# A change to a kernel

A Trainium2 kernel in raw Bass for eight cores. Each change is traced through the code before it is run; then its result is given, and at the end why.

## The inputs

From the reference program:

~~~python
kernel_name = 'mk_adaln_d1_jaxref_1024_43c8be'
def setup_inputs(seed: int = 0):
    np.random.seed(seed)
    _w = jnp.asarray
    def _L0_attn_setup():
        import jax, jax.numpy as jnp
        import numpy as np
        D_MODEL, N_HEADS, N_KV, HEAD_DIM, D_LAT = (1024, 8, 2, 128, 32)
        N_REP = N_HEADS // N_KV
        B, T = (2, 2048)
        key = jax.random.key(seed)
        ks = jax.random.split(key, 8)
        s = lambda fan_in: 1.0 / np.sqrt(fan_in)
        return {'x': jax.random.normal(ks[0], (B, T, D_MODEL), jnp.float32), 'wq': jax.random.normal(ks[1], (D_MODEL, N_HEADS * HEAD_DIM), jnp.float32) * s(D_MODEL), 'wk_down': jax.random.normal(ks[2], (D_MODEL, N_KV * D_LAT), jnp.float32) * s(D_MODEL), 'wv_down': jax.random.normal(ks[3], (D_MODEL, N_KV * D_LAT), jnp.float32) * s(D_MODEL), 'wk_up': jax.random.normal(ks[4], (D_LAT, HEAD_DIM), jnp.float32) * s(D_LAT), 'wv_up': jax.random.normal(ks[5], (D_LAT, HEAD_DIM), jnp.float32) * s(D_LAT), 'wo': jax.random.normal(ks[6], (N_HEADS * HEAD_DIM, D_MODEL), jnp.float32) * s(N_HEADS * HEAD_DIM)}
    _L0_attn_in = _L0_attn_setup()
    def _L0_ffn_setup():
        import jax, jax.numpy as jnp
        import numpy as np
        TOP_K = 2
        key = jax.random.key(seed)
        ks = jax.random.split(key, 8)
        B, T, D, H, E = (2, 2048, 1024, 512, 8)
        s = 1.0 / np.sqrt(D)
        return {'x': jax.random.normal(ks[0], (B, T, D), dtype=jnp.float32), 'W_g': jax.random.normal(ks[1], (D, E), dtype=jnp.float32) * s, 'W_gate': jax.random.normal(ks[2], (E, D, H), dtype=jnp.float32) * s, 'W_up': jax.random.normal(ks[3], (E, D, H), dtype=jnp.float32) * s, 'W_down': jax.random.normal(ks[4], (E, H, D), dtype=jnp.float32) * (1.0 / np.sqrt(H)), 'W_shared_gate': jax.random.normal(ks[5], (D, H), dtype=jnp.float32) * s, 'W_shared_up': jax.random.normal(ks[6], (D, H), dtype=jnp.float32) * s, 'W_shared_down': jax.random.normal(ks[7], (H, D), dtype=jnp.float32) * (1.0 / np.sqrt(H))}
    _L0_ffn_in = _L0_ffn_setup()
    _L0_c = _w((lambda *s: np.random.randn(*s).astype(np.float32) * 0.05)(8, 1024))
    _L0_wmod = _w((lambda *s: np.random.randn(*s).astype(np.float32) * 0.05)(1024, 6 * 1024) * (1024 ** -0.5))
    _d = {
        "L0_attn_x": _L0_attn_in["x"],
        "L0_attn_wq": _L0_attn_in["wq"],
        "L0_attn_wk_down": _L0_attn_in["wk_down"],
        "L0_attn_wv_down": _L0_attn_in["wv_down"],
        "L0_attn_wk_up": _L0_attn_in["wk_up"],
        "L0_attn_wv_up": _L0_attn_in["wv_up"],
        "L0_attn_wo": _L0_attn_in["wo"],
        "L0_ffn_W_g": _L0_ffn_in["W_g"],
        "L0_ffn_W_gate": _L0_ffn_in["W_gate"],
        "L0_ffn_W_up": _L0_ffn_in["W_up"],
        "L0_ffn_W_down": _L0_ffn_in["W_down"],
        "L0_ffn_W_shared_gate": _L0_ffn_in["W_shared_gate"],
        "L0_ffn_W_shared_up": _L0_ffn_in["W_shared_up"],
        "L0_ffn_W_shared_down": _L0_ffn_in["W_shared_down"],
        "L0_c": _L0_c,
        "L0_wmod": _L0_wmod,
    }
    _x0 = _d["L0_attn_x"]
    _d["L0_attn_x"] = jax.random.normal(jax.random.fold_in(jax.random.key(seed), 1), (8, 2048, 1024), dtype=_x0.dtype)
    del _x0
    return _d
~~~

## The kernel

This version passes the check below. Parts that the changes do not touch are left out, as marked.

~~~python
import numpy as np
import ml_dtypes
from contextlib import ExitStack
import concourse.bass as bass
import concourse.mybir as mybir
from concourse.bass_utils import run_bass_kernel_spmd
F32 = mybir.dt.float32
BF16 = mybir.dt.bfloat16
AX = mybir.AxisListType.X
ALU = mybir.AluOpType
ACT = mybir.ActivationFunctionType
T = 2048
D = 1024
NQT = T // 128
NDC = D // 128
LAT = 32
E = 8
# ... lines 18 to 22 left out
MCOL = (0, 1, 2, 4, 3, 5)
# ... lines 24 to 39 left out
def prep_rows(c):
    s = [("st", i) for i in range(4 * c, 4 * c + 4)] + [("rs", c)]
    return s + [("n1", i) for i in range(4 * c, 4 * c + 4)]
def prep_turn(c):
    return [("tr", c, q) for q in range(4)]
def prep_project(c):
    s = [("pj", c, 4, k) for k in range(4)] + [("k2", c)]
    s += [("pj", c, 0, k) for k in range(4)] + [("pj", c, 1, k) for k in range(4)] + [("kn", c)]
    s += [("pj", c, 2, k) for k in range(4)] + [("pj", c, 3, k) for k in range(4)] + [("q2", c)]
    s += [("pj", c, 5, k) for k in range(4)] + [("qn", c)]
    return s
def post(i):
    ahead = [("ldx", i + 2)] if i + 2 < NT else []
    return [ahead + [("out", i, 0), ("out", i, 1)], [("stat", i)], [("n", i)], [("xr", i)], [("rt", i)]]
def post_run(tiles):
    s = []
    for step in range(2 * len(tiles) + 5):
        for n, i in enumerate(tiles):
            k = step - 2 * n
            if 0 <= k < 5:
                s += post(i)[k]
    return s
def spread(units, pieces):
    s, k = [], 0
    for n, u in enumerate(units):
        s.append(u)
        upto = len(pieces) * (n + 1) // len(units)
        s += pieces[k:upto]
        k = upto
    return s
def weave(main, extra):
    s, k = [], 0
    for n, x in enumerate(main):
        s.append(x)
        is_open = x[0] == "pj" and x[2] < 5 and x[3] < 3
        while k < len(extra) * (n + 1) // len(main) and not (is_open and extra[k][0] in ("mr", "wo")):
            s.append(extra[k])
            k += 1
    return s + extra[k:]
def with_weights(s, w):
    return spread(s, w) if w else s
def loads(pages, experts):
    return [("w", e, k) for k in pages for e in experts if not (e == E and k >= 16)]
def attention(c):
    s = []
    for u in range(units_to(c), units_to(c + 1)):
        s.append(("u", u))
        for back in (3,):
            v = u - back
            if v >= 0 and UNITS[v][2] == 4 * UNITS[v][0] + 3:
                s.append(("nz", UNITS[v][0], UNITS[v][1]))
    return s
def merge(units, pieces):
    heads = []
    for x in units:
        if x[0] == "u":
            heads.append([x])
        else:
            heads[-1].append(x)
# ... lines 99 to 105 left out
SLOT = {t: t % 4 if t < 12 else t % 2 for t in range(NT)}
EARLIER = {t: [b for b in range(t) if SLOT[b] == SLOT[t]] for t in range(NT)}
USES = [sum(SLOT[t] == k for t in range(NT)) for k in range(4)]
def shared_tile(t):
    s = [("g", t)]
    if t:
        s.append(("at", t - 1))
    s.append(("u2", t))
    if t + 1 < NT:
        s.append(("xt", t + 1))
    if t:
        s.append(("dn", t - 1))
    if t + 3 < NT:
        s.append(("lh", t + 3))
    if 2 < t + 2 < 14:
        s.append(("ly", t + 2))
    if t in (13, 14):
        s.append(("ly", t + 1))
    return s
def routed_tile(t):
    s = []
    if t + 2 < NT + NR:
        s.append(("gat", t + 2))
    s += [("g", t), ("at", t - 1), ("u2", t)]
    if t + 1 < NT + NR:
        s.append(("xt", t + 1))
    s.append(("dn", t - 1))
    return s
# ... lines 134 to 141 stand in the diff
            s.append(("wqt", dc))
        if dc:
            s.append(("wqf", dc - 1))
    s += [("mc", 0)] + [("ma", 1, k) for k in range(8)] + [("mc", 1)]
# ... lines 146 to 161 stand in the diff
    f = weave(f, w) + loads((12, 13), UPP)
    s += merge(attention(3), f)
    s += [("pv", NU - 2), ("pv", NU - 1), ("nz", 3, 3), ("tail", 0)]
    s += [("lh", 0), ("lh", 1), ("lh", 2), ("ly", 0), ("ly", 1), ("ly", 2)]
    rest = {n: [] for n in range(-1, NT)}
    for n, i in enumerate(range(12, 16)):
        for k in range(5):
            rest[n - 1 + (k + 1) // 2 if k else n - 1] += post(i)[k]
    s += rest[-1]
    s.append(("xt", 0))
    early = loads((20, 21, 22, 4, 5), UPP)
    late = loads((7, 9, 10, 11, 18, 19, 8, 23, 1, 2, 3), UPP)
# ... lines 174 to 195 stand in the diff
        s += routed_tile(t)
        if t > NT:
            s += last[:2]
            del last[:2]
    s += [("at", NT + NR - 1), ("dn", NT + NR - 1)]
    return s
def banks(sched):
    rings = ((0, 1, 2, 3, 4, 5, 6, 7), (6, 7), (2, 3))
    phase, n, at = 0, 0, {}
    for x in sched:
        if x[0] in ("u", "tail"):
            new = 1 if x[0] == "u" else 2
            if new != phase:
                phase, n = new, 0
        if x[0] in ("wup", "wqt", "wqf", "mc", "mr", "wo", "tr", "kn", "qn", "out", "xr", "rt") or (x[0] == "pj" and x[3] == 0):
            at[x] = rings[phase][n % len(rings[phase])]
            n += 1
            if x[0] == "pj":
# ... lines 214 to 216 left out
def build_program():
    nc = bass.Bass("TRN2", target_bir_lowering=False, dynamic_dma_scratch_size=8192)
    dx = nc.dram_tensor("x", [T, D], F32, kind="ExternalInput")
    dwq = nc.dram_tensor("wq", [D, D], F32, kind="ExternalInput")
    dwkd = nc.dram_tensor("wk_down", [D, 64], F32, kind="ExternalInput")
    dwvd = nc.dram_tensor("wv_down", [D, 64], F32, kind="ExternalInput")
# ... lines 223 to 225 left out
    dwg = nc.dram_tensor("w_g", [D, E], F32, kind="ExternalInput")
# ... lines 227 to 232 left out
    dc_in = nc.dram_tensor("c_row", [D], F32, kind="ExternalInput")
    dwmod = nc.dram_tensor("wmod", [D, 6 * D], F32, kind="ExternalInput")
# ... lines 235 to 256 left out
    with ctx:
        def sb(name, shape, dt):
            return nc.alloc_sbuf_tensor(name, shape, dt)
        def sem(name):
            return ctx.enter_context(nc.semaphore(name))
# ... lines 262 to 267 left out
        def high(name, shape, dt, page, off=0):
            return at(name, shape, dt, 8192 * page + 4096 + off)
        wm = low("wm", [128, 8, 2 * D], F32, 0)
# ... lines 271 to 275 left out
        ones32 = high("ones32", [128, 128], F32, 3, 2048)
        wupT = high("wupT", [128, 2, 32], BF16, 3, 2560)
        k2 = high("k2", [128, 512], BF16, 3, 2688)
        wq_aug = [high("wq_aug%d" % h, [128, 4, 4, 128], BF16, 4 + h) for h in range(2)]
        xTr = [high("xTr%d" % k, [128, NDC, 128], BF16, 4, 2048 * k) for k in range(2)]
        h2o = high("h2o", [128, 2, D], BF16, 5)
        acc = [high("acc%d" % m, [128, D], F32, pg) for m, pg in enumerate((6, 17, 6, 14, 6, 14))]
        z_sb = [high("z_sb%d" % k, [128, T], BF16, 7 + k) for k in range(2)]
        wkv_bf = high("wkv_bf", [128, NDC, 128], BF16, 9)
        wv_bf = high("wv_bf", [128, NDC, 64], BF16, 9, 2048)
        ident32 = high("ident32", [128, 128], F32, 9, 3072)
        masked = high("masked", [128, 128], BF16, 9, 3584)
        ob = high("ob", [128, 5, 8], BF16, 9, 3840)
        c_sb = high("c_sb", [128, 8], F32, 9, 3936)
        c_si32 = high("c_si32", [128, 8], F32, 9, 3968)
        sa_col = high("sa_col", [128, 8], F32, 9, 4000)
        ca_col = high("ca_col", [128, 8], F32, 9, 4032)
        knm = high("knm", [8, 2, 4], F32, 9, 4064)
        wqT = high("wqT", [128, 2, 8, 128], BF16, 10)
        wo_pk = high("wo_pk", [128, 2, D], BF16, 10)
        wq_in = high("wq_in", [128, 4, 4 * D], BF16, 11)
        q2 = high("q2", [128, 4, 512], BF16, 11)
        lnt = high("lnt", [128, D], F32, 11)
# ... lines 299 to 304 stand in the diff
        ca1 = high("ca1", [128, D], F32, 22)
        sab = high("sab", [128, D], BF16, 23)
        lg = high("lg", [128, NT, E], F32, 23, 2048)
        wg_bf = high("wg_bf", [128, NDC, 8], BF16, 23, 2560)
        st_bn = high("st_bn", [128, 2, 2, 6], F32, 23, 2688)
        st_mv = high("st_mv", [128, NT, 2], F32, 23, 2784)
        st_l = high("st_l", [128, NQT, 4], F32, 23, 3040)
        r_map = [high("r_map%d" % k, [128, 8, NV, NR], BF16, pg) for k, pg in enumerate((7, 9, 10, 11))]
        r_col = [high("r_col%d" % k, [128, NT, 128], BF16, 18 + k) for k in range(2)]
        r_p = high("r_p", [128, NT, E], F32, 23)
        r_s1 = high("r_s1", [128, NT, E], F32, 23, 512)
        r_s2 = high("r_s2", [128, NT, E], F32, 23, 1024)
        r_v = high("r_v", [128, NT, E], F32, 23, 1536)
# ... lines 318 to 321 left out
        identb = at("identb", [128, 128], BF16, 198656)
# ... lines 323 to 331 left out
        xT = [at("xT%d" % k, [128, NDC, 128], BF16, 204544 + 2048 * k) for k in range(2)]
# ... lines 333 to 352 left out
        r_ex = high("r_ex", [128, 3, NR], F32, 8, 3168)
        nb = at("nb", [128, 4, D], BF16, 212736)
        pT = at("pT", [128, 4, 2, 512], BF16, 200448)
        h_rows = [xg[:, 0, :], xg[:, 1, :]] + [high("h_rows%d" % k, [128, D], BF16, 1, 2048 * (k - 2))[:, :] for k in (2, 3)]
        y_rows = [yb[:, 0, :], yb[:, 1, :]] + [high("y_rows%d" % k, [128, D], F32, k)[:, :] for k in (2, 3)]
        nln = at("nln", [8, 512], F32, 208640)
        bbf = at("bbf", [8, 512], BF16, 210688)
        rl = at("rl", [128, 512], F32, 208640)
        rr = at("rr", [128, 512], F32, 210688)
        sp = [ctx.enter_context(nc.psum_tensor("sp%d" % i, [128, 2, 512], F32)) for i in range(2)]
        ps = [sp[i // 2][:, i % 2, :] for i in range(4)]
        ps += [ctx.enter_context(nc.psum_tensor("ps%d" % i, [128, 512], F32))[:, :] for i in range(4, 8)]
        psb = [p.bitcast(BF16) for p in ps]
# ... lines 366 to 372 stand in the diff
        d_xw = [sem("d_xw%d" % k) for k in range(NX)]
        d_x1 = [sem("d_x1%d" % k) for k in range(NX)]
        d_h2w = [sem("d_h2w%d" % k) for k in range(2)]
        d_hg = [sem("d_hg%d" % k) for k in range(4)]
        d_yl = [sem("d_yl%d" % k) for k in range(4)]
        d_y = [sem("d_y%d" % k) for k in range(4)]
        d_xg = [sem("d_xg%d" % k) for k in range(2)]
        d_wsd = [sem("d_wsd%d" % k) for k in range(2)]
        d_ws, d_w7 = sem("d_ws"), sem("d_w7")
        d_wm = [sem("d_w_" + m) for m in ("gate", "up", "down")]
        d_sc = [sem("d_sc%d" % k) for k in range(2)]
        p_mod, p_wup = sem("p_mod"), sem("p_wup")
        p_wqt, p_wqm, p_wo, p_tr = sem("p_wqt"), sem("p_wqm"), sem("p_wo"), sem("p_tr")
        p_proj, p_nrm = sem("p_proj"), sem("p_nrm")
        p_s, p_pv, p_out = sem("p_s"), sem("p_pv"), sem("p_out")
        p_xr, p_rt, p_rank, p_map = sem("p_xr"), sem("p_rt"), sem("p_rank"), sem("p_map")
        p_xt, p_g, p_u, p_at, p_dn = sem("p_xt"), sem("p_g"), sem("p_u"), sem("p_at"), sem("p_dn")
        v_self, v_init = sem("v_self"), sem("v_init")
# ... lines 391 to 397 stand in the diff
        v_act, v_y = sem("v_act"), sem("v_y")
        a_c, a_n1, a_hT = sem("a_c"), sem("a_n1"), sem("a_hT")
        a_wqT, a_wq, a_proj, a_bd = sem("a_wqT"), sem("a_wq"), sem("a_proj"), sem("a_bd")
        a_exp, a_ln, a_rd, a_rexp, a_silu = sem("a_exp"), sem("a_ln"), sem("a_rd"), sem("a_rexp"), sem("a_silu")
        a_xt, a_aT, a_hot = sem("a_xt"), sem("a_aT"), sem("a_hot")
        g_rs1, g_rstd, g_n1 = sem("g_rs1"), sem("g_rstd"), sem("g_n1")
        g_wsd, g_part = sem("g_wsd"), sem("g_part")
        SCHED = schedule()
        XB = banks(SCHED)
        def n1_done(i):
            return (a_n1, i + 1) if i < 4 else (g_n1, i - 3)
        def hT_at(dc, lo, w):
            c, o = lo // 512, 512 * (dc % 4) + lo % 512
            return hT[:, 2 * c + dc // 4, o:o + w]
        PROJ_DONE = {}
        for c in range(4):
            for n_, r in enumerate((4, 0, 2)):
                PROJ_DONE[(c, r)] = (a_proj, 3 * c + n_ + 1)
            for n_, r in enumerate((1, 3, 5)):
                PROJ_DONE[(c, r)] = (v_proj, 3 * c + n_ + 1)
        PRO = {4: 1, 0: 2, 1: 3, 2: 4, 3: 5, 5: 6}
# ... lines 419 to 429 stand in the diff
                        sync.wait_ge(*n1_done(i - NXR))
                    sync.dma_start(out=xr[:, i % NXR, 0:D], in_=dx[128 * i:128 * (i + 1), :]).then_inc(d_x[i % NXR], 16)
                def load_wsd(n):
                    if n == 0:
                        sync.wait_ge(p_wqt, 8)
                        sync.wait_ge(v_row, 8)
                    if n >= 2:
                        sync.wait_ge(g_wsd, n - 1)
                    c, dch = n // 2, n % 2
                    sync.dma_start(out=wsd_in[n % 2][:], in_=dwsd[128 * c:128 * (c + 1), 512 * dch:512 * (dch + 1)]
                                   ).then_inc(d_wsd[n % 2], 16)
                def load_x(i):
                    if i == 0:
# ... lines 443 to 450 left out
                def store_h2(i):
                    sync.wait_ge(v_h2, i + 1)
                    sync.dma_start(out=d_h2[128 * i:128 * (i + 1), :], in_=h2o[:, i % 2, :]).then_inc(d_h2w[i % 2], 16)
# ... lines 454 to 477 left out
                for item in SCHED:
                    kind, n = item[0], item[1]
                    if kind == "ml":
                        load_mod(n)
                    elif kind == "lx":
# ... lines 483 to 485 left out
                    elif kind == "ldx":
                        load_x(n)
                    elif kind == "stat":
                        store_x1(n)
                    elif kind == "n":
                        store_h2(n)
                    elif kind == "lh":
                        load_h2(n)
                    elif kind == "ly":
                        load_y(n)
                    elif kind == "dn" and n < NT:
                        store_y(n)
                for dch in range(2):
# ... lines 499 to 514 stand in the diff
                    gs = slice(4 * c, 4 * c + 4)
                    gpsimd.wait_ge(v_st, c + 1)
                    if c == 0:
                        gpsimd.wait_ge(d_const, 80)
                    gpsimd.tensor_tensor(st_l[:, gs, 2:3].rearrange("p a b -> p (a b)"),
                                         st_l[:, gs, 1:2].rearrange("p a b -> p (a b)"),
                                         lane_c[:, 3:4].to_broadcast([128, 4]), ALU.pow).then_inc(g_rs1, 1)
                    gpsimd.wait_ge(g_rs1, 2 * c + 1)
                    gpsimd.tensor_tensor(st_l[:, gs, 3:4], st_l[:, gs, 0:1], st_l[:, gs, 2:3],
                                         ALU.mult).then_inc(g_rs1, 1)
                def rstd(i):
                    gpsimd.wait_ge(v_mv, i + 1)
                    gpsimd.tensor_tensor(st_mv[:, i, 1:2], st_mv[:, i, 1:2], lane_c[:, 3:4], ALU.pow).then_inc(g_rstd, 1)
                def normalise1(i):
# ... lines 529 to 532 left out
                    gpsimd.tensor_scalar(nb[:, i % 4, :], xr[:, i % NXR, 0:D], st_l[:, i, 2:3], st_l[:, i, 3:4],
                                         ALU.mult, ALU.add).then_inc(g_n1, 1)
                def weights(e, k):
# ... lines 536 to 550 left out
                    elif k in (7, 9, 10, 11, 18, 19):
                        gpsimd.wait_ge(p_map, 1)
                    elif k == 4:
                        gpsimd.wait_ge(p_rt, NT)
                    elif k == 5:
                        gpsimd.wait_ge(p_xr, NT)
                        for b in range(2):
                            gpsimd.wait_ge(d_h2w[b], 16 * (NT // 2))
                    elif k in (6, 14):
                        gpsimd.wait_ge(p_row, 8)
                    elif k in (8, 23):
                        gpsimd.wait_ge(v_tab, 1)
                    elif k in (12, 13):
                        gpsimd.wait_ge(g_wsd, 8)
# ... lines 565 to 570 stand in the diff
                        gpsimd.wait_ge(d_x1[k - 18], 16 * (NT // NX))
                        gpsimd.wait_ge(v_ln, NT)
                    elif k == 22:
                        gpsimd.wait_ge(v_ln, NT)
                    rows = slice(128 * (k % 8), 128 * (k % 8 + 1))
                    if k < 8:
                        src, done = (dwsg if e == E else dwgate[e])[rows, :], d_wm[0]
                    elif k < 16:
                        src, done = (dwsu if e == E else dwup[e])[rows, :], d_wm[1]
                    else:
                        hc, dch = (k - 16) // 2, k % 2
                        src, done = dwdown[e, 128 * hc:128 * (hc + 1), 512 * dch:512 * (dch + 1)], d_wm[2]
                    if e == E:
                        done = d_ws
# ... lines 585 to 613 left out
                def add_routed(t):
                    r = t - NT
                    if r == 0:
                        for x in range(4):
                            gpsimd.wait_ge(d_y[x], 16 * USES[x])
                    for dch in range(2):
                        cols = slice(512 * dch, 512 * (dch + 1))
                        gpsimd.wait_ge(v_y, 2 * t + dch + 1)
                        if r:
                            gpsimd.wait_ge(d_sc[dch], 16 * r)
                        gpsimd.indirect_dma_start(dy_half[:, :], bass.IndirectOffsetOnAxis(ap=idx_s[:, dch, r:r + 1], axis=0),
                                                  yb[:, t % 2, cols], None, compute_op=ALU.add
                                                  ).then_inc(d_sc[dch], 16)
                for item in SCHED:
# ... lines 628 to 633 stand in the diff
                        factors(n)
                    elif kind == "n1":
                        normalise1(n)
                    elif kind == "stat":
                        rstd(n)
                    elif kind == "s_d":
                        weight_parts()
                    elif kind == "gat":
                        gather(n)
                    elif kind == "dn" and n >= NT:
                        add_routed(n)
            @block.tensor
            def _(pe):
                freed = {}
# ... lines 648 to 650 left out
                def wup():
                    pe.wait_ge(d_id, 32)
                    pe.wait_ge(d_wup, 32)
# ... lines 654 to 659 left out
                def wq_transpose(dc):
                    pe.wait_ge(d_wq[dc], 16)
                    b = XB[("wqt", dc)]
                    claim(b)
                    for h in range(8):
                        t = pe.transpose(psb[b][:, 128 * h:128 * (h + 1)],
                                         wq_in[:, dc // 2, D * (dc % 2) + 128 * h:D * (dc % 2) + 128 * (h + 1)], identb[:])
                    t.then_inc(p_wqt, 1)
                    freed[b] = (a_wqT, dc + 1)
                def wq_fold(dc):
                    pe.wait_ge(a_wqT, dc + 1)
                    if dc == 0:
                        pe.wait_ge(v_wup, 1)
                    b = XB[("wqf", dc)]
                    claim(b)
                    for h in range(8):
                        t = pe.matmul(ps[b][:, 32 * h:32 * (h + 1)], wqT[:, dc % 2, h, :], wupT[:, 0, :],
                                      start=True, stop=True)
                    t.then_inc(p_wqm, 1)
                    freed[b] = (a_wq, dc + 1)
                def mod_columns(m):
                    pe.wait_ge(v_macc, 8 * (m + 1))
# ... lines 682 to 688 stand in the diff
                def mod_rows(m, dch):
                    pe.wait_ge(v_macc, 8 * (m + 1))
                    b = XB[("mr", m, dch)]
                    claim(b)
                    t = pe.matmul(ps[b], ones32[:], acc[m][:, 512 * dch:512 * (dch + 1)], start=True, stop=True)
                    freed[b] = (v_row, 2 * (m - 2) + dch + 1)
                    t.then_inc(p_row, 1)
                def wo_fold(grp, dch):
                    if dch == 0:
                        pe.wait_ge(d_wo[0], 64)
                        pe.wait_ge(d_wo[1], 64)
                    b = XB[("wo", grp, dch)]
                    claim(b)
                    for n, h in enumerate((2 * grp, 4 + 2 * grp, 2 * grp + 1, 5 + 2 * grp)):
                        t = pe.matmul(ps[b][32 * n:32 * n + 32, :], wupT[:, 1, :],
                                      wo_in[:, h // 2, D * (h % 2) + 512 * dch:D * (h % 2) + 512 * (dch + 1)],
                                      start=True, stop=True, skip_group_check=True)
                    t.then_inc(p_wo, 1)
                    freed[b] = (v_wo, 2 * grp + dch + 1)
                def norm_transpose(c, q):
                    for i in (4 * c, 4 * c + 3):
                        pe.wait_ge(*n1_done(i))
                    b = XB[("tr", c, q)]
                    claim(b)
                    for u in range(2):
# ... lines 714 to 720 stand in the diff
                    b = XB[("pj", c, r, part)]
# ... lines 722 to 728 stand in the diff
                    if r < 5:
                        for dc in (2 * part, 2 * part + 1):
                            w = wkv_bf[:, dc, :] if r == 4 else wq_aug[dc // 4][:, dc % 4, r, :]
                            t = pe.matmul(ps[b], w, hT_at(dc, 512 * c, 512), start=(dc == 0), stop=(dc == NDC - 1))
                    else:
                        for dc in range(NDC):
                            t = pe.matmul(ps[b][:, 64 * part:64 * (part + 1)], hT_at(dc, 512 * c + 128 * part, 128),
                                          wv_bf[:, dc, :], start=(dc == 0), stop=(dc == NDC - 1))
                    if part == 3:
                        t.then_inc(p_proj, 1)
                        freed[b] = PROJ_DONE[(c, r)]
                def k_norm(c):
                    pe.wait_ge(v_k2, c + 1)
                    if c == 0:
# ... lines 743 to 746 left out
                    freed[b] = (v_knm, 2 * c + 1)
                def q_norm(c):
                    pe.wait_ge(v_q2, c + 1)
# ... lines 750 to 755 left out
                def scores(u):
# ... lines 757 to 766 left out
                    for hh in range(2):
                        dst = sp[u % 2][:, hh, 0:w]
                        rows = slice(64 * hh, 64 * hh + 33)
                        t = pe.matmul(dst, k_aug[rows, 128 * j:128 * (j + 1)], q_aug[rows, c % 2, q0:q0 + w],
                                      start=True, stop=True)
                    if j >= 4 * c:
                        for hh in range(2):
                            t = pe.matmul(sp[u % 2][:, hh, 0:128], identb[:], masked[:], start=False, stop=True,
# ... lines 775 to 792 left out
                        freed[zb] = (v_z, 4 * c + p + 1)
                def out(i, dch):
                    pe.wait_ge(v_z, 4 * (i // 4 + 1))
                    if i == 0:
                        pe.wait_ge(v_wo, 4)
                    b = XB[("out", i, dch)]
                    claim(b)
                    for pk in range(2):
                        t = pe.matmul(ps[b], z_sb[pk][:, 128 * i:128 * (i + 1)],
                                      wo_pk[:, pk, 512 * dch:512 * (dch + 1)], start=(pk == 0), stop=(pk == 1))
                    t.then_inc(p_out, 1)
                    freed[b] = (v_x1, 2 * i + dch + 1)
                def router_transpose(i):
                    pe.wait_ge(v_h2, i + 1)
# ... lines 807 to 813 stand in the diff
                    pe.wait_ge(v_xr, i + 1)
                    b = XB[("rt", i)]
                    claim(b)
                    for dc in range(NDC):
                        t = pe.matmul(ps[b][:, 0:8], xTr[i % 2][:, dc, :], wg_bf[:, dc, :],
                                      start=(dc == 0), stop=(dc == NDC - 1))
                    t.then_inc(p_rt, 1)
                    freed[b] = (v_lg, i + 1)
                def rank():
                    pe.wait_ge(v_top, 1)
                    claim(3)
                    cols = r_sx[:].rearrange("p a b -> p (a b)")
                    end = E * (NT + 1)
# ... lines 827 to 845 left out
                def x_transpose(t):
                    if t < NT:
                        pe.wait_ge(d_hg[SLOT[t]], 16 * (len(EARLIER[t]) + 1))
                        rows = h_rows[SLOT[t]]
                    else:
                        pe.wait_ge(d_xg[t % 2], 16 * ((t - NT) // 2 + 1))
                        rows = xg[:, t % 2, :]
                    claim(4)
                    for dc in range(NDC):
                        m = pe.transpose(psb[4][:, 128 * dc:128 * (dc + 1)], rows[:, 128 * dc:128 * (dc + 1)], identb[:])
# ... lines 856 to 875 left out
                def gate(t):
# ... lines 877 to 887 left out
                    for dc in range(NDC):
                        m = expert_mm(t, ps[0][:, :], xT[t % 2][:, dc, :], dc, dc == 0, dc == NDC - 1)
                    m.then_inc(p_g, 1)
                    freed[0] = (a_silu, t + 1)
                def up(t):
# ... lines 893 to 895 left out
                    for dc in range(NDC):
                        m = expert_mm(t, ps[1][:, :], xT[t % 2][:, dc, :], 8 + dc, dc == 0, dc == NDC - 1)
                    m.then_inc(p_u, 1)
                    freed[1] = (v_act, t + 1)
                def act_transpose(t):
                    pe.wait_ge(v_act, t + 1)
                    claim(5)
                    for hc in range(4):
                        m = pe.transpose(psb[5][:, 128 * hc:128 * (hc + 1)], act_s[:, 128 * hc:128 * (hc + 1)],
                                         identb[:])
# ... lines 906 to 920 left out
                for item in SCHED:
# ... lines 922 to 936 left out
                    elif kind == "pj":
# ... lines 938 to 954 left out
                    elif kind == "s_c":
# ... lines 956 to 969 left out
            def _(vec):
                done = [0]
                def then(inst):
                    done[0] += 1
                    inst.then_inc(v_self, 1)
                    vec.wait_ge(v_self, done[0])
                def mod_sum(m, k):
                    vec.wait_ge(d_mod[k], 16 * (m + 1))
                    if k == 0:
# ... lines 979 to 986 left out
                        t = vec.tensor_scalar(acc[m][:], wm[:, k, 0:D], c_si32[:, k:k + 1], None, ALU.mult)
                    else:
                        vec.wait_ge(v_macc, 8 * m + k)
                        t = vec.scalar_tensor_tensor(acc[m][:], wm[:, k, 0:D], c_si32[:, k:k + 1], acc[m][:],
# ... lines 991 to 1038 left out
                def hT_copy(c, q):
# ... lines 1040 to 1044 left out
                    vec.tensor_scalar(hT_at(dc, 512 * c, 512), psb[XB[("tr", c, q)]][:, 512:1024], ca_col[:, dc:dc + 1],
# ... lines 1046 to 1048 left out
                def project(c, r):
# ... lines 1050 to 1052 left out
                    bank = ps[XB[("pj", c, r, 3)]]
# ... lines 1054 to 1060 left out
                def k_square(c):
# ... lines 1062 to 1065 left out
                    vec.tensor_tensor(k2[:], ks, ks, ALU.mult).then_inc(v_k2, 1)
                def q_square(c):
# ... lines 1068 to 1074 left out
                    vec.tensor_tensor(q2[:].rearrange("p a b -> p (a b)"), qs, qs, ALU.mult).then_inc(v_q2, 1)
                def k_norm(c):
# ... lines 1077 to 1079 left out
                    vec.reduce_max(knm[:, 0, c:c + 1], ps[XB[("kn", c)]][0:8, :], axis=AX).then_inc(v_knm, 1)
                    vec.wait_ge(v_knm, 2 * c + 1)
                    vec.reduce_max(knm[:, 1, c:c + 1], knm[:, 0, 0:c + 1], axis=AX).then_inc(v_knm, 1)
# ... lines 1083 to 1102 left out
                def normalise(i):
# ... lines 1104 to 1117 left out
                    vec.scalar_tensor_tensor(h2o[:, i % 2, :], lnt[:], st_mv[:, i, 1:2], sab[:], ALU.mult,
                                             ALU.add).then_inc(v_h2, 1)
                def router_copy(i):
# ... lines 1121 to 1125 left out
                    vec.tensor_copy(xTr[i % 2][:].rearrange("p a b -> p (a b)"), psb[XB[("xr", i)]]).then_inc(v_xr, 1)
# ... lines 1127 to 1233 left out
                    elif r < 2:
                        vec.wait_ge(v_tab, 1)
                        vec.wait_ge(d_y[r], 16 * USES[r])
                    for dch in range(2):
                        cols = slice(512 * dch, 512 * (dch + 1))
                        if r > 1:
                            vec.wait_ge(d_sc[dch], 16 * (r - 1))
                        vec.wait_ge(p_dn, 2 * t + dch + 1)
                        if t < NT:
                            row = y_rows[SLOT[t]][:, cols]
                            vec.tensor_tensor(row, row, ps[6 + dch][:, :], ALU.add).then_inc(v_y, 1)
                        else:
                            vec.scalar_tensor_tensor(yb[:, t % 2, cols], ps[6 + dch][:, :], w_slot[:, r:r + 1],
                                                     gbv[:, cols], ALU.mult, ALU.mult).then_inc(v_y, 1)
# ... lines 1248 to 1255 stand in the diff
                        mod_sum(n, item[2])
                    elif kind == "wup":
                        wup()
                    elif kind == "mc":
                        mod_columns(n)
                    elif kind == "mr":
                        mod_rows(n, item[2])
                    elif kind == "wo":
                        wo_fold(n, item[2])
                    elif kind == "st":
                        stats(n)
                    elif kind == "tr":
                        hT_copy(n, item[2])
                    elif kind == "pj" and item[3] == 3:
# ... lines 1270 to 1285 left out
                        router_copy(n)
                    elif kind == "rt":
                        logits(n)
                    elif kind == "s_a":
                        top_sub()
                    elif kind == "s_b":
                        top_two()
                    elif kind == "s_d":
                        one_hots()
                    elif kind == "s_f":
                        slot_tables()
                    elif kind == "u2":
                        gated(n)
                    elif kind == "dn":
# ... lines 1300 to 1307 stand in the diff
                act.dma_start(out=identb[:], in_=d_identb[:, :]).then_inc(d_id, 16)
                act.dma_start(out=lane_c[:], in_=d_lane[:, :]).then_inc(d_const, 16)
                act.dma_start(out=ob[:].rearrange("p a b -> p (a b)"), in_=d_ob[:, :]).then_inc(d_const, 16)
                act.dma_start(out=masked[:], in_=d_mask[:, :]).then_inc(d_const, 16)
                act.dma_start(out=iota[:], in_=d_iota[:, :]).then_inc(d_const, 16)
                act.dma_start(out=tri[:], in_=d_tri[:, :]).then_inc(d_const, 16)
                act.wait_ge(d_c, 16)
                act.activation(c_si32[:], c_sb[:], ACT.Silu).then_inc(a_c, 1)
                def wq_copy(dc):
                    act.wait_ge(p_wqt, dc + 1)
                    if dc >= 2:
                        act.wait_ge(p_wqm, dc - 1)
                    act.copy(wqT[:, dc % 2, :, :].rearrange("p a b -> p (a b)"), psb[XB[("wqt", dc)]]).then_inc(a_wqT, 1)
                def wq_fold(dc):
                    if dc == 0:
                        act.wait_ge(v_init, 1)
                    act.wait_ge(p_wqm, dc + 1)
                    act.copy(wq_aug[dc // 4][:, dc % 4, :, :].rearrange("p a (g n) -> p a g n", g=2)[:, :, :, 0:32],
                             ps[XB[("wqf", dc)]][:, 0:256].rearrange("p (g a n) -> p a g n", g=2, a=4)).then_inc(a_wq, 1)
                def normalise1(i):
# ... lines 1328 to 1330 left out
                    act.activation(nb[:, i, :], xr[:, i, 0:D], ACT.Identity, bias=st_l[:, i, 3:4],
                                   scale=st_l[:, i, 2:3]).then_inc(a_n1, 1)
                def hT_copy(c, q):
# ... lines 1334 to 1337 left out
                    act.activation(hT_at(dc, 512 * c, 512), psb[XB[("tr", c, q)]][:, 0:512], ACT.Identity,
                                   bias=sa_col[:, dc:dc + 1], scale=ca_col[:, dc:dc + 1]).then_inc(a_hT, 1)
                def project(c, r):
# ... lines 1341 to 1343 left out
                    bank = ps[XB[("pj", c, r, 3)]]
# ... lines 1345 to 1353 left out
                def q_norm(c):
                    act.wait_ge(p_nrm, 2 * c + 2)
                    act.wait_ge(v_knm, 2 * c + 2)
# ... lines 1357 to 1389 left out
                def x_copy(t):
# ... lines 1391 to 1393 left out
                    act.copy(xT[t % 2][:].rearrange("p a b -> p (a b)"), psb[4]).then_inc(a_xt, 1)
                def act_copy(t):
# ... lines 1396 to 1398 left out
                    act.copy(actT[:, t % 2, :, :].rearrange("p a b -> p (a b)"), psb[5][:, 0:512]).then_inc(a_aT, 1)
# ... lines 1400 to 1406 left out
                for item in SCHED:
# ... lines 1408 to 1416 left out
                    elif kind == "pj" and item[3] == 3:
# ... lines 1418 to 1424 left out
                    elif kind == "s_b":
                        top_exp()
                    elif kind == "s_d":
# ... lines 1428 to 1439 left out
def kernel(**inputs):
# ... lines 1441 to 1461 left out
    for core in range(8):
# ... lines 1463 to 1465 left out
        in_maps.append(m)
    res = run_bass_kernel_spmd(nc, in_maps, core_ids=list(range(8)))
    return np.stack([res.results[i]["y"][:T] for i in range(8)], axis=0)
~~~

## The check

Each version is built for the chip and then run in the instruction-level simulator with its race detector on. The run must end, and the outputs must be finite and agree with the reference within bounds. A version can fail by a data race, a semaphore race, a deadlock, NaN or inf, wrong values, a read of memory that it has not written, or a refusal by the build. The simulator fills memory that was never written with NaN and refuses most reads of bytes that still belong to an earlier tile.

## Change 1, to the kernel above

~~~diff
--- before.py
+++ after.py
@@ -134,8 +134,8 @@
 LOW = (8, 0, 1, 2)
 UPP = (3, 4, 5, 6)
 def schedule():
-    s = [("ml", 0), ("ml", 1)] + [("lx", i) for i in range(4)] + [("ml", 2)] + [("lx", i) for i in range(4, 8)]
-    s += [("ml", 3)] + [("lx", i) for i in range(8, 12)] + [("ml", 4)] + [("lx", i) for i in range(12, 16)] + [("ml", 5)]
+    s = [("ml", 0), ("ml", 1)] + [("lx", i) for i in range(8)] + [("ml", 2)] + [("lx", i) for i in range(8, 12)]
+    s += [("ml", 3)] + [("lx", i) for i in range(12, 16)] + [("ml", 4), ("ml", 5)]
     s += [("ma", 0, 0), ("wup", 0)] + [("ma", 0, k) for k in range(1, 8)]
     for dc in range(NDC + 1):
         if dc < NDC:
@@ -146,16 +146,18 @@
     sums = [[("ma", m, k) for k in range(8)] for m in range(6)]
     rows = [[("mr", m, 0), ("mr", m, 1)] for m in range(6)]
     fold = [("wo", g, d) for g in range(2) for d in range(2)]
-    s += prep_rows(0) + prep_turn(0) + weave(prep_project(0), sums[2] + prep_rows(1))
-    f = weave(prep_turn(1) + prep_project(1), rows[2] + fold + sums[3] + rows[3])
+    s += prep_rows(0) + prep_turn(0) + weave(prep_project(0), prep_rows(1))
+    f = weave(prep_turn(1) + prep_project(1), sums[2] + rows[2] + fold)
+    f = with_weights(weave(f, prep_rows(2)), [("lwo", h) for h in range(8)] + loads((15, 16, 17), UPP) + loads((16, 17), LOW))
     s += merge(attention(0), f)
-    f = weave(prep_rows(2) + prep_turn(2) + prep_project(2), sums[4] + rows[4] + sums[5] + rows[5])
-    f = with_weights(f, loads((16, 17, 18, 19), LOW) + loads((8, 9, 10, 11), LOW))
+    f = weave(prep_turn(2) + prep_project(2), sums[3] + rows[3] + sums[4] + rows[4])
+    f = with_weights(weave(f, prep_rows(3)), loads((18, 19), LOW) + loads((8, 9, 10, 11), LOW))
     s += merge(attention(1), f)
-    f = with_weights(prep_rows(3) + prep_turn(3) + prep_project(3), loads((15, 16, 17), UPP) + loads((20, 21), LOW))
-    f += [("ldx", 0), ("ldx", 1)] + with_weights(post_run(range(0, 3)), loads((12, 13, 14, 15, 22, 23), LOW))
+    f = weave(prep_turn(3) + prep_project(3), sums[5] + rows[5])
+    f = with_weights(f, loads((12, 13, 14, 15), LOW) + loads((20, 21), LOW))
+    f += [("ldx", 0), ("ldx", 1)] + with_weights(post_run(range(0, 3)), loads((22, 23), LOW) + loads((6, 14), UPP))
     s += merge(attention(2), f)
-    f = with_weights(post_run(range(3, 12)), loads(range(8), LOW) + loads((6, 14, 0), UPP))
+    f = with_weights(post_run(range(3, 12)), loads(range(8), LOW) + loads((0,), UPP))
     w = [("lws", 0), ("lws", 1)]
     for n in range(8):
         w += [("wsd", n)] + ([("lws", n + 2)] if n < 6 else [])
@@ -174,22 +176,17 @@
     for t in range(NT):
         s += shared_tile(t)
         s += rest[t]
-        if t in (5, 6):
-            s += early[:10]
-            del early[:10]
+        if t == 4:
+            s += [("s_a", 0), ("s_b", 0)] + early
         if t == 5:
-            s.append(("s_a", 0))
-        if t == 6:
-            s.append(("s_b", 0))
+            s += [("s_c", 0), ("s_d", 0)]
         if t == 7:
-            s += [("s_c", 0), ("s_d", 0)]
-        if t == 10:
             s.append(("s_e", 0))
-        if t == 11:
+        if t == 8:
             s.append(("s_f", 0))
-        if t >= 11:
-            s += late[:9]
-            del late[:9]
+        if t >= 8:
+            s += late[:7]
+            del late[:7]
     s += [("gat", NT), ("gat", NT + 1), ("xt", NT)]
     last = [("w", 7, k) for k in range(24)]
     for t in range(NT, NT + NR):
@@ -299,6 +296,7 @@
         wsd_in = [high("wsd_in%d" % k, [128, 512], F32, 12 + k) for k in range(2)]
         rsg = high("rsg", [128, 512], F32, 12, 2048)
         rfac = high("rfac", [128, 512], F32, 13, 2048)
+        wk_in = high("wk_in", [128, NDC, 64], BF16, 16)
         wku_s = high("wku_s", [32, 2, 128], F32, 15)
         wo_in = high("wo_in", [128, 4, 4 * D], BF16, 18)
         xw = [high("xw%d" % k, [128, D], F32, 18 + k) for k in range(NX)]
@@ -366,7 +364,7 @@
         d_const, d_id, d_c = sem("d_const"), sem("d_id"), sem("d_c")
         d_x = [sem("d_x%d" % k) for k in range(NXR)]
         d_mod = [sem("d_mod%d" % k) for k in range(8)]
-        d_wup, d_kv = sem("d_wup"), sem("d_kv")
+        d_wup, d_kd, d_kv = sem("d_wup"), sem("d_kd"), sem("d_kv")
         d_wq = [sem("d_wq%d" % k) for k in range(8)]
         d_wo = [sem("d_wo%d" % k) for k in range(2)]
         d_bound = [sem("d_bound%d" % k) for k in range(2)]
@@ -391,7 +389,7 @@
         p_row, v_row = sem("p_row"), sem("v_row")
         v_macc, v_mod, v_wup, v_wo = sem("v_macc"), sem("v_mod"), sem("v_wup"), sem("v_wo")
         v_st, v_hT, v_proj = sem("v_st"), sem("v_hT"), sem("v_proj")
-        v_k2, v_knm, v_q2 = sem("v_k2"), sem("v_knm"), sem("v_q2")
+        v_k2, v_knm, v_q2, v_kvb = sem("v_k2"), sem("v_knm"), sem("v_q2"), sem("v_kvb")
         v_z, v_x1, v_xr, v_h2 = sem("v_z"), sem("v_x1"), sem("v_xr"), sem("v_h2")
         v_mv, v_ln, v_lg = sem("v_mv"), sem("v_ln"), sem("v_lg")
         v_sub, v_top, v_hot, v_tab = sem("v_sub"), sem("v_top"), sem("v_hot"), sem("v_tab")
@@ -419,11 +417,12 @@
         with nc.Block() as block:
             @block.sync
             def _(sync):
+                wmod_k = dwmod.ap().rearrange("(p k) n -> k p n", k=8)
                 def load_mod(m):
                     for k in range(8):
                         if m:
                             sync.wait_ge(v_macc, 8 * (m - 1) + k + 1)
-                        sync.dma_start(out=wm[:, k, 0:D], in_=dwmod[128 * k:128 * (k + 1), D * MCOL[m]:D * (MCOL[m] + 1)]
+                        sync.dma_start(out=wm[:, k, 0:D], in_=wmod_k[k, :, D * MCOL[m]:D * (MCOL[m] + 1)]
                                        ).then_inc(d_mod[k], 16)
                 def load_x1(i):
                     if i >= NXR:
@@ -499,16 +498,13 @@
                     sync.wait_ge(d_sc[dch], 16 * NR)
             @block.gpsimd
             def _(gpsimd):
+                gpsimd.dma_start(out=wk_in[:], in_=dwkd.ap().rearrange("(p k) n -> p k n", k=8)).then_inc(d_kd, 16)
+                gpsimd.dma_start(out=wv_bf[:], in_=dwvd.ap().rearrange("(p k) n -> p k n", k=8)).then_inc(d_kv, 16)
+                gpsimd.dma_start(out=wg_bf[:], in_=dwg.ap().rearrange("(p k) n -> p k n", k=8)).then_inc(d_kv, 16)
+                wq_k = dwq.ap().rearrange("(p k) n -> k p n", k=8)
                 for dc in range(NDC):
-                    gpsimd.dma_start(out=wq_in[:, dc // 2, D * (dc % 2):D * (dc % 2 + 1)],
-                                     in_=dwq[128 * dc:128 * (dc + 1), :]).then_inc(d_wq[dc], 16)
-                gpsimd.wait_ge(v_init, 1)
-                kd, vd = dwkd.ap().rearrange("(k p) n -> p k n", p=128), dwvd.ap().rearrange("(k p) n -> p k n", p=128)
-                gpsimd.dma_start(out=wkv_bf[:, :, 0:32], in_=kd[:, :, 0:32]).then_inc(d_kv, 16)
-                gpsimd.dma_start(out=wkv_bf[:, :, 64:96], in_=kd[:, :, 32:64]).then_inc(d_kv, 16)
-                gpsimd.dma_start(out=wv_bf[:], in_=vd).then_inc(d_kv, 16)
-                gpsimd.dma_start(out=wg_bf[:], in_=dwg.ap().rearrange("(k p) n -> p k n", p=128)).then_inc(d_kv, 16)
-                for h in range(8):
+                    gpsimd.dma_start(out=wq_in[:, dc // 2, D * (dc % 2):D * (dc % 2 + 1)], in_=wq_k[dc]).then_inc(d_wq[dc], 16)
+                def load_wo(h):
                     gpsimd.dma_start(out=wo_in[:, h // 2, D * (h % 2):D * (h % 2 + 1)],
                                      in_=dwo[128 * h:128 * (h + 1), :]).then_inc(d_wo[h // 4], 16)
                 def factors(c):
@@ -565,6 +561,8 @@
                         gpsimd.wait_ge(v_row, 8)
                     elif k == 15:
                         gpsimd.wait_ge(p_wup, 1)
+                    elif k == 16:
+                        gpsimd.wait_ge(v_kvb, 1)
                     elif k == 17:
                         gpsimd.wait_ge(p_mod, 2)
                     elif k in (20, 21):
@@ -628,6 +626,8 @@
                     kind, n = item[0], item[1]
                     if kind == "w":
                         weights(n, item[2])
+                    elif kind == "lwo":
+                        load_wo(n)
                     elif kind == "wsd":
                         scale_wsd(n)
                     elif kind == "rs":
@@ -682,7 +682,7 @@
                     b = XB[("mc", m)]
                     claim(b)
                     for dc in range(NDC):
-                        t = pe.matmul(ps[b][:, dc:dc + 1], acc[m][:, 128 * dc:128 * (dc + 1)], ones32[:, 0:1],
+                        t = pe.matmul(ps[b][:, dc:dc + 1], acc[m][:].rearrange("p (a k) -> p k a", k=8)[:, dc, :], ones32[:, 0:1],
                                       start=True, stop=True)
                     t.then_inc(p_mod, 1)
                     freed[b] = (v_mod, m + 1)
@@ -714,7 +714,7 @@
                         for i in range(4):
                             o = 512 * u + 128 * i
                             t = pe.transpose(psb[b][:, o:o + 128],
-                                             nb[:, i, 128 * (2 * q + u):128 * (2 * q + u + 1)], identb[:])
+                                             nb[:, i, :].rearrange("p (a k) -> p k a", k=8)[:, 2 * q + u, :], identb[:])
                     t.then_inc(p_tr, 1)
                     freed[b] = (v_hT, 4 * c + q + 1)
                 def project(c, r, part):
@@ -722,7 +722,8 @@
                     if part == 0:
                         if c == 0:
                             pe.wait_ge(a_wq, 8)
-                            pe.wait_ge(d_kv, 64)
+                            pe.wait_ge(d_kv, 32)
+                            pe.wait_ge(v_kvb, 1)
                         pe.wait_ge(a_hT, 4 * c + 4)
                         pe.wait_ge(v_hT, 4 * c + 4)
                         claim(b)
@@ -807,7 +808,8 @@
                     b = XB[("xr", i)]
                     claim(b)
                     for dc in range(NDC):
-                        m = pe.transpose(psb[b][:, 128 * dc:128 * (dc + 1)], h2o[:, i % 2, 128 * dc:128 * (dc + 1)], identb[:])
+                        m = pe.transpose(psb[b][:, 128 * dc:128 * (dc + 1)],
+                                         h2o[:, i % 2, :].rearrange("p (a k) -> p k a", k=8)[:, dc, :], identb[:])
                     m.then_inc(p_xr, 1)
                     freed[b] = (v_xr, i + 1)
                 def router(i):
@@ -1248,8 +1250,12 @@
                 vec.memset(ones32[:], 1.0)
                 vec.memset(onesb[:], 1.0)
                 vec.memset(wq_aug[0][:], 0.0)
-                vec.memset(wq_aug[1][:], 0.0)
-                vec.memset(wkv_bf[:], 0.0).then_inc(v_init, 1)
+                vec.memset(wq_aug[1][:], 0.0).then_inc(v_init, 1)
+                then(vec.memset(wkv_bf[:], 0.0))
+                vec.wait_ge(d_kd, 16)
+                for g in range(2):
+                    t = vec.tensor_copy(wkv_bf[:, :, 64 * g:64 * g + 32], wk_in[:, :, 32 * g:32 * g + 32])
+                t.then_inc(v_kvb, 1)
                 for item in SCHED:
                     kind, n = item[0], item[1]
                     if kind == "ma":
@@ -1300,8 +1306,7 @@
                         down(n)
             @block.scalar
             def _(act):
-                act.dma_start(out=c_sb[:], in_=dc_in.ap().rearrange("(k p) -> p k", p=128),
-                              allow_slow_non_contiguous=True).then_inc(d_c, 16)
+                act.dma_start(out=c_sb[:], in_=dc_in.ap().rearrange("(p k) -> p k", k=8)).then_inc(d_c, 16)
                 act.dma_start(out=wku_s[:, 0, :], in_=dwku[:, :]).then_inc(d_wup, 16)
                 act.dma_start(out=wku_s[:, 1, :], in_=dwvu[:, :]).then_inc(d_wup, 16)
                 act.dma_start(out=ident32[:], in_=d_ident32[:, :]).then_inc(d_id, 16)
~~~

### Trace

1. The diff, hunk by hunk.
- `schedule` start: `lx` tiles are regrouped between the `ml` loads on the sync queue.
- Prologue and attention parts: `sums`, `rows`, `prep_rows` and weight loads move between chunks. `lwo` items are new. `XB` is rebuilt from the new order.
- FFN loop: router steps and expert loads come at earlier tiles.
- `wk_in` is new, in the upper half of page 16. Semaphores `d_kd` and `v_kvb` are new.
- `load_mod`, `wq`, `wk_down`, `wv_down`, `w_g` and `c` use the layout row = 8p + k.
- gpsimd: the wait on `v_init` goes, the kv DMAs change, and `load_wo` becomes scheduled. Page 16 waits for `v_kvb`.
- PE: strided views in `mod_columns`, `norm_transpose` and `router_transpose`. `d_kv` drops from 64 to 32.
- Vector: the `wkv_bf` memset, then two copies from `wk_in`.

2. Layout of the contraction index. `c_sb[p,k]` is c[8p+k] and `wm[:,k]` holds row 8p+k, so the sums agree. `mod_columns` takes `"p (a k) -> p k a"`, so partition a, column dc holds feature 8a+dc. `nb` and `h2o` are transposed by the same view, and `wq_k[dc]`, `wk_in`, `wv_bf` and `wg_bf` all place row 8p+dc on partition p. The gathered FFN rows still use `128 * dc` with contiguous expert rows. The permutation is consistent on both sides of every changed product.

3. Does anything read `wkv_bf` or `wk_in` before it is written? The memset goes through `then`, so its completion is awaited. `vec.wait_ge(d_kd, 16)` covers the one DMA into `wk_in`. Two copies fill columns 0:32 and 64:96, and the second carries `v_kvb`. Both queue on Vector. PE waits `v_kvb` 1 and `d_kv` 32, which is two DMAs of 16. The first copy carries no increment, but the Vector queue is strict FIFO by the Trainium skill's TensorE page, with operations started only after the pipe empties. `v_init` now follows the `wq_aug` memsets, which is what ScalarE's `wq_fold` needs. Nothing fails here.

4. Can the sync queue wait on itself? `ml 2` waits `v_macc` 9..16 (sums of m=1). `ml 3` waits 17..24, now produced in attention(0), and `lx 12`..`15` come after it and serve `prep_rows(3)` in attention(1). `ml 4` needs `sums[3]` in attention(1), and `ml 5` needs `sums[4]`, also there; `sums[5]` is in attention(2). Each wait points to an earlier schedule item. NXR's value is left out. For 4 or 8 the tile waits n1(i−NXR) also point backwards. No cycle shows.

5. Can gpsimd wait for its own later item? In attention(0) there are 55 units (32 + 14 + 9) and 26 weight pieces. If LOW page 16 waits for n1 of tile 8 (the wait lines are left out), n1(8) is unit 37 and the first page-16 LOW piece follows unit 45. n1(9) is unit 43 and page 17 begins after unit 51. The order holds.

6. Do the two banks of phase 1 still suffice? `banks` uses `rings[1] = (6, 7)` from the first `("u", ...)`. Takers are `tr`, `kn`, `qn`, `mr`, `wo` and a `pj` with part 0. A `pj` keeps its bank over parts 0..3. While one is open, only one other taker fits, since the second comes back to the same bank. The guard is `is_open = x[0] == "pj" and x[2] < 5 and x[3] < 3`, which excludes r = 5. So the question is how many `mr`/`wo` fall between `("pj", c, 5, 0)` and `("pj", c, 5, 3)`.

7. Attention(0) by hand. Main: `tr` n=0..3, pj4 4..7, k2 8, pj0 9..12, pj1 13..16, kn 17, pj2 18..21, pj3 22..25, q2 26, pj5 27..30, qn 31: 32 items. Extra: eight `ma` (0..7), `mr` 8, 9, `wo` 10..13: 14 items. The limit is 14(n+1)//32.
- n=20: limit 9, but pj2 part 2 is open, so `mr` 8 is held; n=21 places it.
- n=22..24: held. n=25: limit 11, places `mr` 9 and `wo(0,0)`.
- n=26: 378//32 = 11, nothing.
- n=27, `("pj",1,5,0)`: 392//32 = 12, not held, places `wo(0,1)`.
- n=28: 406//32 = 12, nothing.
- n=29, `("pj",1,5,2)`: 420//32 = 13, places `wo(1,0)`.
- n=30, part 3: 434//32 = 13, nothing.
Two takers lie inside the open r=5 group. The later weave adds only `st`, `rs` and `n1`, and `u`/`nz` draw no ring bank. If pj5 holds bank b, `wo(0,1)` gets the other and `wo(1,0)` gets b.

8. The old order for comparison: 16 extras ended `mr, mr`, placed at n=29 and n=31, so only one fell inside. In the new attention(1), 20 extras give the first late `mr` at n=30, after part 3. In attention(2), 10 extras put one `mr` at n=28. Only chunk 1 collides.

9. What the collision does. `claim(b)` in `wo_fold` depends on `freed[b]`. `project` sets `freed[b] = PROJ_DONE[(c, r)]` only at part 3, so nothing holds `wo(1,0)` back on account of pj5. It writes all 128 partitions × 512 columns of b with `start=True`, over columns 0..191 of the V projection, then sets `freed[b] = (v_wo, 3)`. Next `("pj",1,5,3)` writes columns 192..255 of the same bank, and `claim(b)` is called only for `part == 0`. Vector, after `p_wo`, evacuates that bank for `wo_pk` and raises `v_wo`. Nothing in part 3 waits for `v_wo`. The PE write and the Vector read of b are unordered and overlap in columns. The Trainium skill's PSUM page makes a PE write against a Vector read of one bank and quadrant a collision error. V values for chunk 1 would be destroyed as well.

10. Remaining places. UPP pages 6 and 14 wait `p_row` 8, after `rows[5]` in the same part. LOW 12..15 now mix with project(3); their waits are left out, but the producers need no later gpsimd item. The router steps keep their mutual order.

11. Weighing. The overlap in step 7 is fixed when the program is built, and step 9 shows two unordered accesses to one PSUM bank. Wrong values would follow too, but the race is met first by a race detector. The unseen `claim` and the end of `banks` leave a little doubt. The forecast is a data race on bank 6 or 7 during chunk 1's V projection.

Verdict before the run: it fails with a data race (chance of passing: 8 in 100).

### Result

The version failed with a data race.

~~~text
PsumBankConflict: PSUM bank conflict (core 0): DVE READ(ps7) and the earlier PE WRITE(ps7) both use PSUM bank 7, partitions 0-31, and nothing orders them: the earlier instruction is PE instruction #494 and engine DVE is only synchronized with PE instructions through #478.
Prior Instruction I-2232 :  PE Matmult out=[dt.float32@ps7_set+192:[[512, 128], [1, 64]]] in=[dt.bfloat16@wv_bf_90_set+448:[[512, 128], [1, 64]], dt.bfloat16@hT_69_set+14208:[[32768, 128], [1, 128]]] start_tensor_calc=False stop_tensor_calc=True tile_size=(128, 128) tile_position=(0, 0)  update:S[p_proj]++1
Current Instruction I-9266 : DVE TensorTensor out=[dt.bfloat16@wo_pk_100_set+1024:[[2048, 128], [1, 512]]] in=[dt.float32@ps7_set:[[512, 128], [1, 512]], dt.bfloat16@gbv_135_set:[[1024, 128], [1, 512]]] op=AluOpType.mult  update:S[v_wo]++1
~~~

## Trying a fix

Steps 6, 7 and 9 found this fault: PE #494 is part 3 of chunk 1's V projection (ps7+192, `p_proj`), and the DVE read is the `("wo", 1, 0)` evacuation (`wo_pk`, `v_wo`). The `weave` guard must also hold `mr`/`wo` while an r = 5 bank is open, wherever counts fall.

~~~diff
--- before.py
+++ after.py
@@ -72,5 +72,5 @@
     for n, x in enumerate(main):
         s.append(x)
-        is_open = x[0] == "pj" and x[2] < 5 and x[3] < 3
+        is_open = x[0] == "pj" and x[3] < 3
         while k < len(extra) * (n + 1) // len(main) and not (is_open and extra[k][0] in ("mr", "wo")):
             s.append(extra[k])
~~~

No ring taker can now fall inside any projection. In attention(0), `wo(0,1)` and `wo(1,0)` follow part 3, so `claim` of bank 7 waits for `PROJ_DONE[(1, 5)]`. In attention(2), one `mr` moves likewise. Item counts, and the places of the later weaves, stay the same. The main risk is a second fault hidden by the first, in the moved loads, the earlier router steps or the left-out page waits. Chance of passing: 80 in 100.

The patched version passed the check.

The run confirms that holding `mr` and `wo` until part 3 cures the race; the patched version was not run on a chip. The hidden fault named as a risk did not show. The guard gives up placing `mr` and `wo` inside r = 5 groups, the harmless single `mr` of attention(2) included. "must also hold" is too strong: keeping two takers from one open group by reordering the extras would serve too. No other printed place needs mending.

## Why change 1 failed

The rule is one open group per ring bank: on a two-bank ring, a second taker inside the group returns to its bank. It comes from `banks` and the part-3 `freed`. Before the change no wait protected these lines; the count of 16 extras did, with one `mr` inside the group. A chip is harmed: V columns 0 to 191 are overwritten whatever the timing, and the PSUM page makes the overlapping access a collision error.

The trace in hindsight. The forecast was right. Step 7 decided it; its counts recompute, and step 9 gives the mechanism. The message settles the bank left as "bank 6 or 7": it is 7. The patched version passed with only the guard changed, so the waits that steps 4, 5, 9 and 10 took partly from left-out lines brought no second fault in this check.

Step 3 is false in "operations started only after the pipe empties": the VectorE page says that an op that is not held starts earlier, and that the DRAIN is no data-visibility fence. FIFO issue alone does not show the first `wkv_bf` copy complete; the `v_kvb` increment on the second copy, which comes later in the same Vector queue, covers it.

Step 6 is false in "Takers are `tr`, `kn`, `qn`, `mr`, `wo` and a `pj` with part 0": `banks` also lists `out`, `xr` and `rt`, which occur in phase 1.

Step 4 is false in "Each wait points to an earlier schedule item" and in "also point backwards": all `ml` and `lx` items stand at the start of `SCHED`, before the `ma` and `n1` items that they wait for. No cycle follows, because those later items need only loads that come earlier in the sync queue than the load that waits for them.

To carry over. When a change reorders work woven into open groups that keep their PSUM bank over several parts on a two-bank ring, count the bank takers between each group's first and last part: a second one returns to the group's own bank unless a guard holds it back.
